# A change to a kernel

A Trainium2 kernel in raw Bass. Each change is traced through the code before it is run; then its result is given, and at the end why.

## The inputs

From the reference program:

~~~python
kernel_name = 'mk_decoder_postln_d1_seqx_r4_5ae26f'
~~~

The reference program's inputs, by name, type and shape:

~~~text
x: float32 [16, 112, 256]
ctx_768: float32 [16, 375, 192]
L0_attn_Wq: float32 [256, 256]
L0_attn_Wk: float32 [256, 64]
L0_attn_Wv: float32 [256, 64]
L0_attn_Wo: float32 [256, 256]
L0_xattn_Wq: float32 [256, 1024]
L0_xattn_Wk: float32 [192, 1024]
L0_xattn_Wv: float32 [192, 1024]
L0_xattn_Wout: float32 [1024, 256]
L0_xattn_bout: float32 [256]
L0_ffn_W1: float32 [1024, 256]
L0_ffn_b1: float32 [1024]
L0_ffn_W2: float32 [256, 1024]
L0_ffn_b2: float32 [256]
~~~

## The kernel

This version passes the check below. Parts that the changes do not touch are left out, as marked.

~~~python
from contextlib import ExitStack
import concourse.bass as bass
from concourse import mybir
F32 = mybir.dt.float32
F16 = mybir.dt.float16
ALU = mybir.AluOpType
ACT = mybir.ActivationFunctionType
AX = mybir.AxisListType
P = 128
NB, T, D = 16, 112, 256
NT = NB * T
NH_S, NG, DH_S = 16, 4, 16
NJ = NH_S // NG
DPAD = 32
SC, CD = 375, 192
NKEY = NB * SC
NH, DH = 8, 128
# ... lines 18 to 20 left out
WSCALE = 32.0
# ... lines 22 to 26 left out
QB = 256
NQB = NT // QB
QT = QB // P
KC = GT * P
QC = 448
NQC = NT // QC
# ... lines 33 to 35 left out
SIM_SCALE = 1.5 * DH ** -0.5
LIFT = 5.545177444479562 / SIM_SCALE
WA_Q, WA_K, WA_V = 0, NJ * P, NJ * P + P
WA_N = WA_V + NG * DH_S
CH = 1000
W12 = D * FF // P
WP = W12 // 4
# ... lines 43 to 51 left out
def build(nc, xT, x, WA, Wo, ctxT, Wq, Wk, Wv, Wout, bout, W1T, b1, W2T, b2, o_dram, out):
    with ExitStack() as top:
# ... lines 54 to 56 left out
        def at(off, name, shape, dt):
            return nc.alloc_sbuf_tensor_at(name, shape, dt, offset=base + off)
        def sem(name):
            return top.enter_context(nc.semaphore(name))
        psum = top.enter_context(nc.psum_tensor("psum", [P, 8, 512], F32))
# ... lines 62 to 64 left out
        KREG = VREG2 + 18528
        VREG = KREG + 2 * NKP * 2
        VTAIL = VREG + 18528
        QREG = VTAIL + 5664
        RING = QREG + 2048
        EREG = RING + SLOTS * 4096
        RUN = EREG + (NEH + NEL) * 2048
        FOLD = RUN + 2048
        SMALL = FOLD + 1024
        assert SMALL + 1056 <= SBUF
        yT_hi = at(0, "yT_hi", [P, 2, NT], F16)
        yT_lo = at(7168, "yT_lo", [P, 2, NT], F16)
# ... lines 77 to 90 left out
        NRAW = len(raw)
# ... lines 92 to 98 left out
        s_raw, s_b2, s_bias = [sem(f"raw{r}") for r in range(NRAW)], sem("b2"), sem("bias")
        s_keep, s_back, s_late = sem("res_out"), sem("res_back"), sem("late_weights")
        s_wsave, s_pack = sem("w_saved"), sem("w_pack")
# ... lines 102 to 108 left out
        NTP = NT + 16
        x32 = at(KREG, "x32", [P, 2, NT], F32)
        wa32 = at(KREG + 14336, "wa32", [P, 2, WA_N], F32)
        wa_hi = at(KREG + 19968, "wa_hi", [P, 2, WA_N], F16)
        stage = [at(VREG + r * 8192, f"stage{r}", [P, 2, INNER], F32) for r in range(2)]
# ... lines 114 to 121 stand in the diff
        wo32 = [at(o, f"wo{i}", [P, D], F32) for i, o in enumerate((RING + 11 * 4096 + 3072, RING + 43392))]
        rden = at(FOLD, "rden", [P, 2, T], F32)
        mx = [at(FOLD + 896 + 32 * r, f"mx{r}", [T, 2, 8], F16) for r in range(2)]
        low_rows = at(FOLD + 960, "low_rows", [P, 1], F32)
        neg16 = at(FOLD + 992, "neg16", [T, T], F16)
        ones48 = at(FOLD + 1216, "ones48", [T, 3 * DH_S], F32)
        w1_32 = stage[0][:, :, :].rearrange("p k n -> p (k n)")
        wout32 = stage[1][:, :, :].rearrange("p k n -> p (k n)")
        wsplit = at(VREG2, "wsplit", [P, 2, W12], F16)
        w2_32 = at(VREG2 + 8192, "w2_32", [P, W12], F32)
        t12 = at(VREG + 8192, "t12", [P, 2, W12], F16)
        below = at(VREG, "below", [P, W12], F16)
        ones = at(EREG + 15584, "ones", [P, P], F32)
        sum_p = at(FOLD + 1408, "sum_p", [P, 8], F32)
        scale, above_of, below_of = [at(FOLD + 1440 + 32 * i, n, [P, 2], F32)
                                     for i, n in enumerate(("scale", "above_of", "below_of"))]
        s_w1, s_w2, s_wout = sem("a_w1"), sem("a_w2"), sem("a_wout")
        s_abs, s_total, s_t, s_tern, s_wl = sem("a_abs"), sem("a_total"), sem("a_t"), sem("a_ternary"), sem("a_wout_lo")
        s_tsave = sem("a_late_saved")
# ... lines 141 to 152 stand in the diff
        l_n, l_t, l_hi, l_lo = [sem("l_" + n) for n in ("n", "t", "hi", "lo")]
        st_full, st_hi, st_free = sem("st_full"), sem("st_hi"), sem("st_free")
        NORMS = {11: (0, 1), 12: (2, 3), 13: (4, 5), 14: (6, 7), 15: (8, 9)}
        STATS = {8: 0, 10: 1, 13: 2}
        START = {b: [("k", b - 2)] for b in range(2, NB - 2)}
# ... lines 158 to 162 left out
            return sum(len(START[c]) for c in range(2, b)) + x
        def halves(n, src):
            return [(lambda st: st[:, 0, 0:n], src[0:P]), (lambda st: st[0:64, 1, 0:n], src[P:CD]),
                    (lambda st: st[64:P, 1, 0:n], src[P:CD])]
        tasks = [[(lambda st: st[:, :, 0:INNER], Wq.rearrange("(k p) n -> p k n", p=P))],
# ... lines 168 to 174 stand in the diff
        k_lo = at(KREG + NKP * 2, "k_lo", [P, NKP], F16)
        v_main = [at(o, f"v_main{i}", [P, MAIN_T, VW], F16) for i, o in enumerate((VREG, VREG2))]
        v_tail = at(VTAIL, "v_tail", [P, NKT - MAIN_T, VW], F16)
        q_hi = at(QREG, "qx_hi", [P, 2, QB], F16)
        q_lo = at(QREG + 1024, "qx_lo", [P, 2, QB], F16)
        ring = at(RING, "ring", [P, SLOTS, GT * QB], F32)
        e_hi = [at(EREG + i * 2048, f"e_hi{i}", [P, GT * QB], F16) for i in range(NEH)]
        e_lo = [at(EREG + (NEH + i) * 2048, f"e_lo{i}", [P, GT * QB], F16) for i in range(NEL)]
        run_max = at(RUN, "run_max", [P, GT * QB], F16)
        fold = at(FOLD, "fold", [P, 2 * QB], F16)
        row_max = at(SMALL, "row_max", [P, QT], F16)
        fold_t = at(14592, "fold_t", [P, 2, QT, P], F16)
# ... lines 187 to 189 left out
        s_lo_odd = sem("b_lo_odd")
        (s_qk, s_kept, s_max, s_sub, s_hi, s_exp, s_cast, s_lo, s_av, s_fold, s_bc, s_den, s_oev, s_olo, s_od,
         s_init) = [
            sem("b_" + n) for n in ("qk", "kept", "max", "sub", "hi", "exp", "cast", "lo", "av", "fold",
                                    "bc", "den", "oev", "olo", "od", "init")]
        s_side, s_half, s_free = sem("b_side"), sem("b_half"), sem("b_free")
        s_turned, s_row = sem("b_turned"), sem("b_row")
# ... lines 197 to 243 left out
        FIRST = (0, 4, 8, 12, NTL)
# ... lines 245 to 249 left out
        s_ident2 = sem("t_ident2")
# ... lines 251 to 275 left out
        (t_bias, t_tr, t_hi, t_lo, t_wp, t_n, t_cp, t_n3, t_add, t_nt, t_yh, t_yl, t_f1, t_ge, t_hh, t_hl, t_f2, t_add2,
         t_bn, t_bn2, t_ag, t_sq, t_ag3, t_sq3, t_shift,
         t_n3a, t_last, t_out) = [
            sem("t_" + n) for n in ("bias", "tr", "hi", "lo", "wp", "n", "cp", "n3", "add", "nt", "yh", "yl", "f1", "ge",
                                    "hh", "hl", "f2", "add2", "bn", "bn2", "ag", "sq", "ag3", "sq3", "shift", "n3a", "last",
                                    "out")]
        with nc.Block() as block:
            @block.tensor
            def _(pe):
                def scores(f, more, more_sides, s, qpar):
# ... lines 286 to 292 left out
                    for i in range(tiles_of(s)):
                        keys = slice((s * GT + i) * P, (s * GT + i + 1) * P)
                        for n, (k, q) in enumerate(((k_hi, q_hi), (k_hi, q_lo), (k_lo, q_hi))):
                            mm = pe.matmul(psum[:, 2 * (f % 2) + i // 2, (i % 2) * QB:(i % 2 + 1) * QB],
                                           lhsT=k[:, keys], rhs=q[:, qpar, :], start=(n == 0), stop=(n == 2))
                    mm.then_inc(s_qk, 1)
                def attend(f, more, more_sides):
# ... lines 300 to 311 left out
                    for i in range(tiles_of(s)):
                        tile = s * GT + i
                        last_tile = tile == NKT - 1
                        keys = slice(0, LAST_KEYS if last_tile else P)
                        for t in range(QT):
                            cols = slice(i * QB + t * P, i * QB + (t + 1) * P)
                            out_t = psum[:, 4 + n % 2, O_AT[t]:O_AT[t] + OW]
                            if t == 0:
                                pe.matmul(psum[:, 4 + n % 2, 0:VW], lhsT=e_hi_f[keys, cols], rhs=v_f[keys, i, :],
                                          start=(s == 0 and i == 0), stop=False)
                            else:
                                pe.matmul(out_t, lhsT=e_hi_f[keys, cols], rhs=v_f[keys, i, 0:OW],
                                          start=False, stop=False)
                                pe.matmul(out_t[:, 0:DH], lhsT=e_hi_f[keys, cols], rhs=v_f[keys, i, OW:VW],
                                          start=False, stop=False)
# ... lines 327 to 358 stand in the diff
                                       lhsT=qs[:, 2 * r + jj, batch_tokens(b, P)], rhs=kb_hi[:, :, batch_tokens(b)],
                                       start=True, stop=True)
                    mm.then_inc(h_s, 1)
                def scores_turned(b, r):
# ... lines 363 to 374 stand in the diff
                        for j in range(NJ):
                            col = (j % 2) * NG + 2 * r + gg
                            mm = pe.matmul(psum[:, 2 + gg, j * T:(j + 1) * T],
                                           lhsT=mx[b % 2][:, j // 2, col:col + 1].broadcast_to([T, P]),
                                           rhs=neg16[:, :], start=False, stop=(j == NJ - 1))
# ... lines 380 to 387 stand in the diff
                                i = ((b * NG + g) * 2 + 1 - jp) * DH_S
                                lhsT = vs[:, i:i + 2 * DH_S] if half == 0 else \
                                    ones48[:, (1 - jp) * DH_S:(3 - jp) * DH_S]
                                w = prob[(2 * b + g // 2) % 3][:, g % 2, :, :].rearrange(
                                    "p (jj jp) t -> p jp jj t", jp=2)[:, jp]
                                mm = pe.matmul(psum[g * DPAD:(g + 1) * DPAD, 4, half * 2 * T:(half + 1) * 2 * T]
                                               .rearrange("p (jj t) -> p jj t", jj=2), lhsT=lhsT, rhs=w,
                                               start=(jp == 0), stop=(jp == 1), tile_position=(0, g * DPAD))
                    mm.then_inc(h_av, 1)
                def project(b):
                    pe.wait_ge(h_nrm, b + 1)
                    if b:
                        pe.wait_ge(h_add, b)
                    for jj in range(2):
                        mm = pe.matmul(psum[0:T, 5, 0:D], lhsT=attT[:, jj, :], rhs=wo32[jj][:, :],
                                       start=(jj == 0), stop=(jj == 1))
                    mm.then_inc(h_wop, 1)
                def norm_transposes(b):
# ... lines 406 to 408 left out
                    for k in range(2):
                        mm = pe.transpose(psum[:, 6, k * T:(k + 1) * T], res[:, b, k * P:(k + 1) * P],
                                          ident[0:T, 0:T])
                    mm.then_inc(l_t, 1)
                def key_product(bank, h, c):
                    whi, wlo, wshi, wslo = [wpack[h % 2][:, 4 + j, :] for j in range(4)]
                    n = cols_of_keys(c)
                    for x, (w, y) in enumerate(((whi, ctx_hi), (whi, ctx_lo), (wlo, ctx_hi),
                                                (wshi, ctx_s), (wslo, ctx_s))):
                        mm = pe.matmul(psum[:, bank, 0:n], lhsT=w, rhs=y[:, c * KC:c * KC + n],
                                       start=(x == 0), stop=(x == 4))
                    return mm
                def value_product(bank, h, g):
                    whi, wlo, wshi, wslo = [wpack[h % 2][:, 8 + j, :] for j in range(4)]
                    for i in range(tiles_of(g)):
                        keys = slice((g * GT + i) * P, (g * GT + i + 1) * P)
                        for x, (y, w) in enumerate(((ctx_hi, whi), (ctx_hi, wlo), (ctx_lo, whi),
                                                    (ctx_s, wshi), (ctx_s, wslo))):
                            mm = pe.matmul(psum[:, bank, i * DH:(i + 1) * DH], lhsT=y[:, keys], rhs=w,
                                           start=(x == 0), stop=(x == 4))
                    return mm
                def query_product(bank, h, q0):
                    for x, (k, w, y) in enumerate([(k, w, y) for k in range(2) for w, y in (
                            (0, yT_hi), (0, yT_lo), (2, yT_hi))]):
                        mm = pe.matmul(psum[:, bank, 0:QB], lhsT=wpack[h % 2][:, w + k, :],
                                       rhs=y[:, k, q0:q0 + QB], start=(x == 0), stop=(x == 5))
                    return mm
                def cols_of_keys(c):
                    return tiles_of(c) * P
                def start_task(b, x):
                    what, index = START[b][x]
                    number = start_number(b, x)
                    if number:
                        pe.wait_ge(st_free, number)
                    if what == "k":
                        pe.wait_ge(s_staged, 3 + min(-(-(index + 1) * KC // CH), NKEY // CH))
                        key_product(7, 0, index).then_inc(st_full, 1)
                    else:
# ... lines 447 to 465 stand in the diff
                            weighted_v(b - 1)
                        if b == 8:
                            pe.wait_ge(s_abs, 9)
                            pe.matmul(psum[:, 6, 0:8], lhsT=ones[:, :], rhs=sum_p[:, :],
                                      start=True, stop=True).then_inc(s_total, 1)
# ... lines 471 to 476 stand in the diff
                            start_task(b, 0)
                        if b:
                            project(b - 1)
                        if norms:
                            norm_transposes(norms[1])
                        if b in START and len(START[b]) > 1:
                            start_task(b, 1)
                    weighted_v(NB - 1)
                def side(n, s, past, number):
                    what, index, h = side_of(n, s)
                    pe.wait_ge(s_free, number)
                    if what == "k":
                        mm = key_product(7, h, index)
                    elif what == "v":
                        if index == 0 and h >= 2:
                            pe.wait_ge(s_pack, past * 16 + (h - 1) * 16)
                        mm = value_product(7, h, index)
                    else:
                        mm = query_product(7, h, index % NQB * QB)
                    mm.then_inc(s_side, 1)
                def spread(n, n_at):
# ... lines 498 to 500 left out
                    for t in range(QT):
                        mm = pe.matmul(psum[:, 6, t * P:(t + 1) * P],
                                       lhsT=row_max[:, t:t + 1].broadcast_to([P, P]), rhs=ident16[:, :],
                                       start=True, stop=True)
                    mm.then_inc(s_bc, 1)
                def o_transposes(i):
# ... lines 507 to 512 left out
                    for h in range(NH):
                        mm = pe.transpose(psum[:, h // 4, (h % 4) * P:(h % 4 + 1) * P], raw[i % NRAW][:, h, :],
                                          ident2[:, :])
                    mm.then_inc(t_tr, 1)
                def o_project(i, heads=range(NH)):
# ... lines 518 to 527 left out
                    for h in heads:
                        for n, (o, w) in enumerate(((oT_hi, wout_hi), (oT_hi, wout_lo), (oT_lo, wout_hi))):
                            mm = pe.matmul(psum[:, bank_of_projection(p), (i % 2) * D:(i % 2 + 1) * D],
                                           lhsT=o[i % 2][:, h, :], rhs=w[:, h, :],
                                           start=(h == 0 and n == 0), stop=(h == NH - 1 and n == 2))
                    if heads[-1] == NH - 1:
                        mm.then_inc(t_wp, 1)
                def n_transposes(p):
# ... lines 536 to 541 left out
                    for r in range(2):
                        for k in range(2):
                            mm = pe.transpose(psum[:, 5, k * 2 * P + r * P:k * 2 * P + (r + 1) * P],
                                              norm2[(2 * p + r) % 4][:, k * P:(k + 1) * P], ident2[:, :])
                    mm.then_inc(t_nt, 1)
                def up(c, turns):
                    pe.wait_ge(t_yl, pairs_before(c + 1))
                    n_cols = columns(c)
                    for f in turns:
# ... lines 551 to 553 left out
                        for n, (k, y) in enumerate([(k, y) for k in range(2) for y in (yT_hi, yT_lo)]):
                            mm = pe.matmul(psum[:, 2 + turn % 3, 0:n_cols], lhsT=w1t[:, k, f * P:(f + 1) * P],
                                           rhs=y[:, k, FIRST[c] * P:FIRST[c] * P + n_cols],
                                           start=(n == 0), stop=(n == 3))
                        mm.then_inc(t_f1, 1)
                def down(p, tiles_of_pair=(0, 1)):
# ... lines 560 to 568 left out
                    for r in tiles_of_pair:
                        cols = slice((2 * p + r - FIRST[c]) * P, (2 * p + r - FIRST[c] + 1) * P)
                        for n, (f, y) in enumerate([(f, y) for f in range(NF) for y in (hT_hi, hT_lo)]):
                            if r == 0 and y is hT_hi:
                                pe.wait_ge(t_hl, c * NF + f + 1)
                            mm = pe.matmul(output_of(2 * p + r), lhsT=y[c % 2][:, f, cols], rhs=w2t[:, f, :],
                                           start=(n == 0), stop=(n == 2 * NF - 1))
                        if r == 1 or p == 6:
                            mm.then_inc(t_f2, 1)
# ... lines 578 to 608 left out
                for i, (f, n, s) in enumerate(steps()[0:LEAD]):
                    if i < 2:
                        pe.wait_ge((h_mx, h_exp)[i], 2 * NB)
                    if (n, s) == (-1, 10):
                        pe.wait_ge(l_lo, NB)
# ... lines 614 to 662 left out
            def _(a):
                def keep_scores(f):
# ... lines 665 to 671 left out
                    a.activation(ring[:, f % SLOTS, 0:n], pair(f)[:, 0:n], ACT.Copy).then_inc(s_kept, 1)
                def exp_half(f):
# ... lines 674 to 677 left out
                    a.activation(e_hi[f % NEH][:, 0:n], ring[:, f % SLOTS, 0:n], ACT.Exp,
                                 scale=SIM_SCALE).then_inc(s_hi, 1)
                def exp_full(f):
# ... lines 681 to 684 left out
                    a.activation(slot, slot, ACT.Exp, scale=SIM_SCALE).then_inc(s_exp, 1)
                def high_half(n, s, number):
                    what, index, h = side_of(n, s)
# ... lines 688 to 690 left out
                    elif what == "k":
                        cols = slice(index * KC, index * KC + tiles_of(index) * P)
# ... lines 693 to 699 left out
                    a.activation(dst, src, ACT.Copy, scale=1 / WSCALE).then_inc(s_half, 1)
                def store_output(n):
# ... lines 702 to 704 left out
                    for t in range(QT):
                        a.activation(o_buf[:, t, :], psum[:, 4 + n % 2, O_AT[t]:O_AT[t] + DH], ACT.Copy,
                                     scale=o_den[:, t:t + 1]).then_inc(s_oev, 1)
                def split_weights():
                    a.wait_ge(s_wa, 16)
                    for k in range(2):
                        a.activation(wa_hi[:, k, 0:WA_V].rearrange("p (m u d) -> p m u d", u=2, d=DH_S),
                                     wa32[:, k, 0:WA_V].rearrange("p (m e) -> p m e", e=DPAD)[:, :, 0:DH_S]
                                     .unsqueeze(2).broadcast_to([P, NJ * NG + NG, 2, DH_S]),
# ... lines 714 to 728 stand in the diff
                    u = 2 * b + r
                    a.wait_ge(h_st, u + 1)
                    if u >= 3:
                        a.wait_ge(h_av, (u - 3) // 2 + 1)
                    a.activation(prob[u % 3][:, :, :, :].rearrange("p g j t -> p g (j t)"), psum[0:T, 2:4, 0:NJ * T],
                                 ACT.Exp, scale=DH_S ** -0.5).then_inc(h_exp, 1)
                def roots(i):
                    of = rstd[:, 4 * i:4 * i + 4]
                    a.wait_ge(s_agg, 6 * i + 5)
                    a.activation(of, of, ACT.Sqrt).then_inc(s_sq, 1)
                def norm_high(b):
                    a.wait_ge(l_t, b + 1)
                    a.activation(yT_hi[:, :, batch_tokens(b)],
                                 psum[:, 6, 0:2 * T].rearrange("p (k t) -> p k t", k=2),
                                 ACT.Copy).then_inc(l_hi, 1)
                def start_task(b, x):
                    what, index = START[b][x]
                    a.wait_ge(st_full, start_number(b, x) + 1)
                    if what == "q":
                        dst, src = q_hi[:, index, :], psum[:, 7, 0:QB]
                    else:
                        n = tiles_of(index) * P
                        dst, src = k_hi[:, index * KC:index * KC + n], psum[:, 7, 0:n]
# ... lines 752 to 759 stand in the diff
                        norms = NORMS[b] if b in NORMS else ()
                        exp_weights(b, 0)
                        if b - 1 in STATS:
                            roots(STATS[b - 1])
                        exp_weights(b, 1)
# ... lines 765 to 772 left out
                def o_high(i):
# ... lines 774 to 776 left out
                    a.activation(oT_hi[i % 2][:, :, :].rearrange("p (c h) t -> p c (h t)", c=2), psum[:, 0:2, :],
                                 ACT.Copy).then_inc(t_hi, 1)
                def second_root(c):
                    of = inv2[:, FIRST[c]:FIRST[c + 1]]
                    a.wait_ge(t_ag, FIRST[c + 1] + 2 * c + 1)
                    a.activation(of, of, ACT.Sqrt).then_inc(t_sq, 1)
                def third_root(c):
                    of = inv3[:, FIRST[c]:FIRST[c + 1]]
                    a.wait_ge(t_ag3, FIRST[c + 1] + 2 * c + 1)
                    a.activation(of, of, ACT.Sqrt).then_inc(t_sq3, 1)
                def n_high(p):
                    a.wait_ge(t_nt, p + 1)
                    a.activation(yT_hi[:, :, 2 * p * P:2 * (p + 1) * P],
                                 psum[:, 5, :].rearrange("p (k t) -> p k t", k=2), ACT.Copy).then_inc(t_yh, 1)
# ... lines 791 to 833 left out
                def third_norms(c):
                    a.wait_ge(t_shift, c)
                    for i in tiles(c):
                        a.activation(res2[:, i, :], res2[:, i, :], ACT.Identity, bias=shift3[:, i:i + 1],
                                     scale=inv3[:, i:i + 1]).then_inc(t_n3a, 1)
# ... lines 839 to 873 left out
            def _(v):
# ... lines 875 to 899 left out
                def subtract(f):
# ... lines 901 to 904 left out
                    v.scalar_tensor_tensor(slot, slot, LIFT, psum[:, 6, 0:QB].unsqueeze(1).broadcast_to([P, t, QB]),
                                           ALU.add, ALU.subtract).then_inc(s_sub, 1)
# ... lines 907 to 911 left out
                def add_low(n):
                    v.wait_ge(s_oev, n * QT + QT)
                    v.scalar_tensor_tensor(o_buf[:, 0, :], psum[:, 4 + n % 2, OW:VW], o_den[:, 0:1], o_buf[:, 0, :],
                                           ALU.mult, ALU.add).then_inc(s_olo, 1)
                def low_weights(f):
# ... lines 917 to 919 left out
                    v.tensor_tensor(e_lo[f % NEL][:, 0:n], ring[:, f % SLOTS, 0:n], e_hi[f % NEH][:, 0:n],
                                    ALU.subtract).then_inc(s_lo_odd, 1)
                def low_half(n, s, halves):
                    what, index, h = side_of(n, s)
                    v.wait_ge(s_half, halves)
                    if what == "q":
                        ins = low_part(q_hi[:, index % 2, :], q_lo[:, index % 2, :], psum[:, 7, 0:QB])
                    elif what == "k":
                        cols = slice(index * KC, index * KC + tiles_of(index) * P)
                        ins = low_part(k_hi[:, cols], k_lo[:, cols], psum[:, 7, 0:tiles_of(index) * P])
                    else:
                        t = tiles_of(index)
                        group = v_of(h, index)
                        ins = low_part(group[:, :, 0:DH], group[:, :, OW:VW],
                                       psum[:, 7, 0:t * DH].rearrange("p (g d) -> p g d", g=t))
                    ins.then_inc(s_free, 1)
# ... lines 936 to 943 stand in the diff
                    v.wait_ge(s_split, 3)
                    for k in range(2):
                        for u in range(2):
                            lo, hi = [t[:, k, 0:WA_V].rearrange("p (m u d) -> p u m d", u=2, d=DH_S)[:, u]
                                      for t in (wa_lo, wa_hi)]
                            v.scalar_tensor_tensor(
                                lo, wa32[:, k, 0:WA_V].rearrange("p (m e) -> p m e", e=DPAD)[:, :, 0:DH_S],
                                WSCALE, hi, ALU.mult, ALU.subtract).then_inc(s_split, 1)
                    v.scalar_tensor_tensor(wa_lo[:, :, WA_V:WA_N], wa32[:, :, WA_V:WA_N], WSCALE,
                                           wa_hi[:, :, WA_V:WA_N], ALU.mult, ALU.subtract).then_inc(s_split, 1)
                def mask():
                    v.wait_ge(s_const, 1)
                    v.tensor_reduce(low_rows[:, :], ident[:, :].rearrange("p (g e) -> p g e", e=DPAD)[:, :, DH_S:DPAD],
# ... lines 957 to 979 stand in the diff
                    if b >= 2:
                        v.wait_ge(h_st, 2 * b - 2)
                    v.tensor_reduce(mx[b % 2][:, r, :].rearrange("p (j g) -> p j g", j=2),
                                    psum[0:T, maxima_bank(u):maxima_bank(u) + 2, 0:NG * T].rearrange(
                                        "p j (g t) -> p j g t", g=NG),
                                    AX.X, ALU.max).then_inc(h_mx, 1)
                def normalise(b):
                    out_t = [psum[:, 4, half * 2 * T:(half + 1) * 2 * T].rearrange("p (jj t) -> p jj t", jj=2)
                             for half in range(2)]
                    v.wait_ge(h_av, b + 1)
                    if b:
                        v.wait_ge(h_nrm, b)
# ... lines 992 to 995 left out
                    v.tensor_tensor(attT[:, :, :], out_t[0], rden[:, :, :], ALU.mult).then_inc(h_nrm, 1)
                def residual(b):
                    v.wait_ge(h_wop, b + 1)
                    v.tensor_tensor(res[:, b, :], psum[0:T, 5, 0:D], res[:, b, :], ALU.add).then_inc(h_add, 1)
                    v.wait_ge(h_add, b + 1)
                    v.bn_stats(stats[:, b, :], res[:, b, :]).then_inc(h_bn, 1)
                def statistics(i):
# ... lines 1003 to 1006 left out
                    of = slice(4 * i, 4 * i + 4)
                    v.tensor_scalar(rstd[:, of], meanvar[:, of, 1], LN_EPS, None, ALU.add).then_inc(s_agg, 1)
                def inverse(i):
                    of = rstd[:, 4 * i:4 * i + 4]
                    v.wait_ge(s_sq, i + 1)
                    v.reciprocal(of, of).then_inc(s_agg, 1)
                    v.wait_ge(s_agg, 6 * i + 6)
                def norm_low(b):
                    v.wait_ge(l_hi, b + 1)
                    v.tensor_tensor(yT_lo[:, :, batch_tokens(b)],
                                    psum[:, 6, 0:2 * T].rearrange("p (k t) -> p k t", k=2),
                                    yT_hi[:, :, batch_tokens(b)], ALU.subtract).then_inc(l_lo, 1)
                def start_task(b, x):
                    what, index = START[b][x]
# ... lines 1021 to 1023 left out
                    else:
                        n = tiles_of(index) * P
                        cols = slice(index * KC, index * KC + n)
# ... lines 1027 to 1033 left out
                def thresholds():
# ... lines 1035 to 1037 left out
                                    AX.X, ALU.add).then_inc(s_t, 1)
                    v.wait_ge(s_t, 1)
                    v.tensor_scalar(scale[:, :], sum_p[:, 0:2], 1.0 / (D * FF), 1e-8,
                                    ALU.mult, ALU.max).then_inc(s_t, 1)
                    v.wait_ge(s_t, 2)
                    v.tensor_scalar(above_of[:, :], scale[:, :], 0.5, None, ALU.mult).then_inc(s_t, 1)
# ... lines 1044 to 1061 stand in the diff
                            maxima(b + 1, 0)
                        if b - 1 in STATS:
                            inverse(STATS[b - 1])
                        if b:
                            normalise(b - 1)
                        if b == 8:
# ... lines 1068 to 1073 stand in the diff
                            start_task(b, 0)
                        if b:
                            residual(b - 1)
                        if norms:
                            norm_low(norms[1])
                        if b in START and len(START[b]) > 1:
# ... lines 1080 to 1085 left out
                def o_low(i):
                    v.wait_ge(t_hi, i + 1)
                    v.tensor_tensor(oT_lo[i % 2][:, :, :].rearrange("p (c h) t -> p c (h t)", c=2), psum[:, 0:2, :],
                                    oT_hi[i % 2][:, :, :].rearrange("p (c h) t -> p c (h t)", c=2),
                                    ALU.subtract).then_inc(t_lo, 1)
                def first_residual(p):
                    of = res2[:, 2 * p:2 * p + 2, :]
                    v.wait_ge(t_bias, 2 * p + 2)
                    v.wait_ge(t_wp, 2 * p + 2)
                    v.scalar_tensor_tensor(of, psum[:, bank_of_projection(p), :].rearrange("p (i d) -> p i d", i=2),
                                           1 / WSCALE, of, ALU.mult, ALU.add).then_inc(t_add, 1)
# ... lines 1097 to 1106 left out
                def second_norms(c):
                    of = inv2[:, FIRST[c]:FIRST[c + 1]]
                    v.wait_ge(t_sq, c + 1)
                    v.reciprocal(of, of).then_inc(t_ag, 1)
                    v.wait_ge(t_ag, FIRST[c + 1] + 2 * c + 2)
                    for i in tiles(c):
# ... lines 1113 to 1115 left out
                        v.tensor_scalar(norm2[i % 4][:, :], res2[:, i, :], mean2[:, i, 0:1], inv2[:, i:i + 1],
                                        ALU.subtract, ALU.mult).then_inc(t_n, 1)
                def n_low(p):
                    of = slice(2 * p * P, 2 * (p + 1) * P)
                    v.wait_ge(t_yh, p + 1)
                    v.tensor_tensor(yT_lo[:, :, of], psum[:, 5, :].rearrange("p (k t) -> p k t", k=2),
                                    yT_hi[:, :, of], ALU.subtract).then_inc(t_yl, 1)
                def hidden_low(c, turns):
                    n_cols = columns(c)
                    for f in turns:
# ... lines 1126 to 1129 left out
                        v.tensor_tensor(hT_lo[c % 2][:, f, 0:n_cols], h32[turn % 3][:, 0:n_cols],
                                        hT_hi[c % 2][:, f, 0:n_cols], ALU.subtract).then_inc(t_hl, 1)
                def second_residual(p):
                    of = res2[:, 2 * p:2 * p + 2, :]
# ... lines 1134 to 1153 left out
                def third_inverse(c):
                    of = inv3[:, FIRST[c]:FIRST[c + 1]]
                    v.wait_ge(t_sq3, c + 1)
                    v.reciprocal(of, of).then_inc(t_ag3, 1)
                    if c in (1, 2):
                        v.wait_ge(t_ag3, FIRST[c + 1] + 2 * c + 2)
                        v.scalar_tensor_tensor(shift3[:, FIRST[c]:FIRST[c + 1]], mean3[:, FIRST[c]:FIRST[c + 1], 0], -1.0,
                                               of, ALU.mult, ALU.mult).then_inc(t_shift, 1)
                def last_norms():
                    v.wait_ge(t_ag3, NTL + 8)
                    for i in tiles(3):
                        v.tensor_scalar(res2[:, i, :], res2[:, i, :], mean3[:, i, 0:1], inv3[:, i:i + 1],
                                        ALU.subtract, ALU.mult).then_inc(t_last, 1)
# ... lines 1167 to 1263 left out
            def _(g):
# ... lines 1265 to 1279 left out
                def third_norms():
                    g.wait_ge(t_ag3, FIRST[1] + 2)
                    for i in tiles(0):
                        g.tensor_scalar(res2[:, i, :], res2[:, i, :], mean3[:, i, 0:1], inv3[:, i:i + 1],
                                        ALU.subtract, ALU.mult).then_inc(t_n3, 1)
                run = chain(g, s_g)
                run(g.memset(ident[:, :], 0.0))
                g.affine_select(out=ident[:, :], in_=ident[:, :], compare_op=ALU.not_equal, fill=1.0,
# ... lines 1288 to 1294 stand in the diff
                g.memset(ones48[:, DH_S:2 * DH_S], 1.0).then_inc(s_prep, 1)
                g.wait_ge(s_prep, 1)
                for c in (7, 11):
                    run(g.memset(wall[64:P, :, c, :], 0.0))
                loaded = [0, 0]
                for i, task in enumerate(tasks):
# ... lines 1301 to 1334 left out
                g.tensor_tensor(wsplit[:, 1, :], wout32, wsplit[:, 0, :], ALU.subtract).then_inc(s_wl, 1)
                g.wait_ge(s_wl, 1)
                def norms(i):
                    g.wait_ge(s_agg, 6 * i + 6)
                    for b in range(4 * i, 4 * i + 4):
                        g.tensor_scalar(res[:, b, :], res[:, b, :], meanvar[:, b, 0:1], rstd[:, b:b + 1],
                                        ALU.subtract, ALU.mult).then_inc(l_n, 1)
                g.wait_ge(s_t, 4)
                for i, (w32, temp) in enumerate(((w1_32, t12[:, 1, :]), (w2_32[:, :], below[:, :]))):
                    for x in range(4):
                        of = slice(x * WP, (x + 1) * WP)
                        run(g.tensor_scalar(t12[:, i, of], w32[:, of], above_of[:, i:i + 1], None, ALU.is_gt))
                        run(g.tensor_scalar(temp[:, of], w32[:, of], below_of[:, i:i + 1], None, ALU.is_lt))
                        g.tensor_tensor(t12[:, i, of], t12[:, i, of], temp[:, of], ALU.subtract).then_inc(s_tern, 1)
# ... lines 1349 to 1356 left out
                for f in range(NF_ALL):
# ... lines 1358 to 1376 left out
                    g.tensor_tensor(e_lo[f % NEL][:, 0:n], slot, e_hi[f % NEH][:, 0:n],
                                    ALU.subtract).then_inc(s_lo, 1)
# ... lines 1379 to 1389 left out
            def _(sp):
                sp.dma_start(wa32[:, :, :], WA.rearrange("(k p) n -> p k n", p=P)).then_inc(s_wa, 16)
                for c in range(NQC):
                    cols = slice(c * QC, (c + 1) * QC)
                    sp.dma_start(x32[:, :, cols], xT[:, cols].rearrange("(k p) t -> p k t", p=P)).then_inc(s_x[c], 16)
                for i, task in enumerate(tasks):
# ... lines 1396 to 1399 left out
                    if i == 1:
                        for g in range(NG):
                            for jj in range(2):
                                row = (2 * g + jj) * DPAD
                                sp.dma_start(wo32[jj][g * DPAD:(g + 1) * DPAD, :],
                                             Wo[row:row + DPAD, :]).then_inc(s_wo, 16)
# ... lines 1406 to 1516 left out
~~~

## The check

Each version is built for the chip and then run in the instruction-level simulator with its race detector on. The run must end, and the outputs must be finite and agree with the reference within bounds. A version can fail by a data race, a semaphore race, a deadlock, NaN or inf, wrong values, a read of memory that it has not written, or a refusal by the build. The simulator fills memory that was never written with NaN and refuses most reads of bytes that still belong to an earlier tile.

## Change 1, to the kernel above

~~~diff
--- before.py
+++ after.py
@@ -114,8 +114,8 @@
         prob = [at(o, f"prob{i}", [T, 2, NJ, T], F32)
                 for i, o in enumerate((VREG + 16384, VREG + 19968, EREG + 12000))]
         qs = at(RING, "qs", [P, NJ, NTP], F16)
-        kb_hi, kb_lo = [at(RING + 4 * NTP * 2 * i, n, [P, NG, NTP], F16)
-                        for i, n in ((1, "kb_hi"), (2, "kb_lo"))]
+        kb_hi = at(RING + 4 * NTP * 2, "kb_hi", [P, NG, NTP], F16)
+        kc_hi, kc_lo = [at(RING + (8 + i) * NTP * 2, n, [P, NTP], F16) for i, n in enumerate(("kc_hi", "kc_lo"))]
         vs = at(EREG, "vs", [T, (NB * NG * 2 + 1) * DH_S], F32)
         wa_lo = at(EREG + 8288, "wa_lo", [P, 2, WA_N], F16)
         attT = at(EREG + 11104, "attT", [P, 2, T], F32)
@@ -141,12 +141,15 @@
         SUMS = {6: 0, 7: 1}
         assert VREG + 23552 <= QREG and RING + 12 * NTP * 2 <= RING + 43392 and NTP * 24 <= 43392
         s_x, s_wa, s_wo, s_res = [sem(f"a_x{c}") for c in range(NQC)], sem("a_wa"), sem("a_wo"), sem("a_res")
-        s_xh, s_xs = sem("a_xh"), sem("a_xs")
+        s_xh, s_xa, s_xs = sem("a_xh"), sem("a_xa"), sem("a_xs")
         s_stage = [sem(f"a_stage{r}") for r in range(2)]
         s_staged = sem("a_staged")
         s_const, s_g, s_prep, s_zero, s_split = sem("a_const"), sem("a_g"), sem("a_prep"), sem("a_zero"), sem("a_split")
         s_mask = sem("a_mask")
-        s_pj, s_ph, s_pl = sem("a_pj"), sem("a_ph"), sem("a_pl")
+        s_pj, s_ph, s_pl, s_kd = sem("a_pj"), sem("a_ph"), sem("a_pl"), sem("a_kd")
+        s_vj, s_v = sem("a_vj"), sem("a_v")
+        def rows_of(c):
+            return (NJ, 0, 1, 2, 3) if c < NQC - 1 else (NJ, 2, 3, 0, 1)
         (h_s, h_mx, h_st, h_exp, h_av, h_rd, h_nrm, h_wop, h_add, h_bn) = [
             sem("h_" + n) for n in ("s", "mx", "st", "exp", "av", "rd", "nrm", "wop", "add", "bn")]
         s_agg, s_sq = sem("l_agg"), sem("l_sq")
@@ -168,7 +171,9 @@
                  halves(INNER, Wk), halves(INNER, Wv)]
         tasks += [halves(CH, ctxT[:, c * CH:(c + 1) * CH]) for c in range(NKEY // CH)]
         def maxima_bank(u):
-            return 6 if u == 1 else 0
+            return 6 if u < 2 else 0
+        def values_bank(i):
+            return (5, 7)[i]
         def batch_tokens(b, n=T):
             return slice(b * T, b * T + n)
         k_hi = at(KREG, "k_hi", [P, NKP], F16)
@@ -327,32 +332,49 @@
                             mm = pe.matmul(out_t, lhsT=e_lo_f[keys, cols], rhs=v_f[keys, i, 0:OW],
                                            start=False, stop=last_tile and t == QT - 1)
                     mm.then_inc(s_av, 1)
-                def splits():
-                    return enumerate([(k, wt, xt) for k in range(2) for wt, xt in (
-                        (wa_hi, yT_hi), (wa_hi, yT_lo), (wa_lo, yT_hi))])
+                def chunk_products(c, j, pairs, first, last):
+                    cols = slice(c * QC, (c + 1) * QC)
+                    w = slice(WA_Q + j * P, WA_Q + (j + 1) * P)
+                    for n, (k, (wt, xt)) in enumerate([(k, p) for p in pairs for k in range(2)]):
+                        mm = pe.matmul(psum[:, j, 0:QC], lhsT=wt[:, k, w], rhs=xt[:, k, cols],
+                                       start=first and n == 0, stop=last and n == 2 * len(pairs) - 1)
+                    return mm
+                def project_first():
+                    rows = rows_of(0)
+                    pe.wait_ge(s_split, 3)
+                    pe.wait_ge(s_xh, 1)
+                    for j in rows[0:3]:
+                        chunk_products(0, j, [(wa_hi, yT_hi)], True, False)
+                    pe.wait_ge(s_xs, 1)
+                    for j in rows[0:3]:
+                        chunk_products(0, j, [(wa_hi, yT_lo)], False, False)
+                    pe.wait_ge(s_split, 8)
+                    for j in rows[0:3]:
+                        chunk_products(0, j, [(wa_lo, yT_hi)], False, True).then_inc(s_pj, 1)
+                    for j in rows[3:5]:
+                        chunk_products(0, j, [(wa_hi, yT_hi), (wa_hi, yT_lo), (wa_lo, yT_hi)], True,
+                                       True).then_inc(s_pj, 1)
                 def project_chunk(c):
-                    cols = slice(c * QC, (c + 1) * QC)
                     pe.wait_ge(s_xs, c + 1)
-                    for j in (NJ, 0, 1, 2, 3):
-                        if c:
-                            pe.wait_ge(s_pl, (c - 1) * 9 + (4 if j == NJ else 6 + j))
-                        w = slice(WA_Q + j * P, WA_Q + (j + 1) * P)
-                        for n, (k, wt, xt) in splits():
-                            mm = pe.matmul(psum[:, j, 0:QC], lhsT=wt[:, k, w], rhs=xt[:, k, cols],
-                                           start=(n == 0), stop=(n == 5))
-                        mm.then_inc(s_pj, 1)
+                    for j in rows_of(c):
+                        pe.wait_ge(s_pl, (c - 1) * 5 + rows_of(c - 1).index(j) + 1)
                         if j == NJ:
-                            if c:
-                                pe.wait_ge(s_pl, (c - 1) * 9 + 5)
-                            for i in range(QC // T):
-                                for n, (k, wt, xt) in splits():
-                                    mm = pe.matmul(psum[0:T, 5, i * 64:(i + 1) * 64],
-                                                   lhsT=xt[:, k, batch_tokens(4 * c + i)],
-                                                   rhs=wt[:, k, WA_V:WA_N], start=(n == 0), stop=(n == 5))
-                            mm.then_inc(s_pj, 1)
+                            pe.wait_ge(s_kd, c * 4)
+                        chunk_products(c, j, [(wa_hi, yT_hi), (wa_hi, yT_lo), (wa_lo, yT_hi)], True,
+                                       True).then_inc(s_pj, 1)
+                def project_values(half):
+                    if half == 1:
+                        pe.wait_ge(h_mx, 2)
+                    for i in range(8):
+                        for n, (k, wt, xt) in enumerate([(k, wt, xt) for k in range(2) for wt, xt in (
+                                (wa_hi, yT_hi), (wa_hi, yT_lo), (wa_lo, yT_hi))]):
+                            mm = pe.matmul(psum[0:T, values_bank(half), i * 64:(i + 1) * 64],
+                                           lhsT=xt[:, k, batch_tokens(8 * half + i)],
+                                           rhs=wt[:, k, WA_V:WA_N], start=(n == 0), stop=(n == 5))
+                    mm.then_inc(s_vj, 1)
                 def self_scores(b, r):
                     u = 2 * b + r
-                    if u >= 2:
+                    if u >= 1:
                         pe.wait_ge(h_mx, u)
                     for jj in range(2):
                         mm = pe.matmul(psum[:, maxima_bank(u) + jj, 0:NG * T].rearrange("p (g t) -> p g t", g=NG),
@@ -363,12 +385,12 @@
                     u = 2 * b + r
                     if u:
                         pe.wait_ge(h_exp, u)
-                    for n, kb in enumerate((kb_hi, kb_lo)):
+                    for n, kc in enumerate((kc_hi, kc_lo)):
                         for gg in range(2):
                             g = 2 * r + gg
                             of = slice(g * DPAD, (g + 1) * DPAD)
                             pe.matmul(psum[:, 2 + gg, 0:NJ * T].rearrange("p (j t) -> p j t", j=NJ),
-                                      lhsT=kb[of, g, batch_tokens(b, P)], rhs=qs[of, :, batch_tokens(b)],
+                                      lhsT=kc[of, batch_tokens(b, P)], rhs=qs[of, :, batch_tokens(b)],
                                       start=(n == 0), stop=False, tile_position=(g * DPAD, 0))
                     pe.wait_ge(h_mx, 2 * b + 2)
                     for gg in range(2):
@@ -380,8 +402,7 @@
                     mm.then_inc(h_st, 1)
                 def weighted_v(b):
                     pe.wait_ge(h_exp, 2 * b + 2)
-                    if b:
-                        pe.wait_ge(h_nrm, b)
+                    pe.wait_ge(*(h_nrm, b) if b else (s_v, 2))
                     for half in range(2):
                         for jp in range(2):
                             for g in range(NG):
@@ -447,19 +468,24 @@
                         pe.wait_ge(l_lo, -(-(index + 1) * QB // T))
                         query_product(7, 0, index * QB).then_inc(st_full, 1)
                 def self_attention():
-                    pe.wait_ge(s_split, 8)
-                    for c in range(NQC):
-                        project_chunk(c)
-                    pe.wait_ge(s_pl, 9 * NQC - 2)
+                    project_first()
+                    project_chunk(1)
                     self_scores(0, 0)
-                    pe.wait_ge(s_pl, 9 * NQC)
+                    project_chunk(2)
                     self_scores(0, 1)
+                    project_chunk(3)
                     pe.wait_ge(s_mask, 3)
                     pe.wait_ge(s_wo, 128)
                     pe.wait_ge(s_prep, 1)
                     for b in range(NB):
                         norms = NORMS[b] if b in NORMS else ()
+                        if b == 0:
+                            pe.wait_ge(s_pl, 5 * NQC - 2)
                         scores_turned(b, 0)
+                        if b == 0:
+                            project_values(0)
+                            pe.wait_ge(s_pl, 5 * NQC)
+                            pe.wait_ge(s_kd, 4 * NQC)
                         if b + 1 < NB:
                             self_scores(b + 1, 0)
                         if b:
@@ -471,6 +497,8 @@
                         scores_turned(b, 1)
                         if b + 1 < NB:
                             self_scores(b + 1, 1)
+                        if b == 0:
+                            project_values(1)
                         if norms:
                             norm_transposes(norms[0])
                         if b in START:
@@ -714,15 +742,20 @@
                                      ACT.Copy, scale=WSCALE).then_inc(s_split, 1)
                     a.activation(wa_hi[:, :, WA_V:WA_N], wa32[:, :, WA_V:WA_N], ACT.Copy,
                                  scale=WSCALE).then_inc(s_split, 1)
+                def high_x(c):
+                    cols = slice(c * QC, (c + 1) * QC)
+                    a.wait_ge(s_x[c], 16)
+                    a.activation(yT_hi[:, :, cols], x32[:, :, cols], ACT.Copy).then_inc(s_xa, 1)
                 def evacuate_chunk(c):
                     cols = slice(c * QC, (c + 1) * QC)
-                    a.wait_ge(s_pj, c * 6 + 1)
+                    a.wait_ge(s_pj, c * 5 + 1)
+                    a.activation(kc_hi[:, cols], psum[:, NJ, 0:QC], ACT.Copy, scale=1 / WSCALE).then_inc(s_ph, 1)
                     for g in range(NG):
                         of = slice(g * DPAD, (g + 1) * DPAD)
                         a.activation(kb_hi[of, g, cols], psum[of, NJ, 0:QC], ACT.Copy,
-                                     scale=1 / WSCALE).then_inc(s_ph, 1)
-                    for j in range(NJ):
-                        a.wait_ge(s_pj, c * 6 + j + 3)
+                                     scale=1 / WSCALE).then_inc(s_kd, 1)
+                    for i, j in enumerate(rows_of(c)[1:]):
+                        a.wait_ge(s_pj, c * 5 + i + 2)
                         a.activation(qs[:, j, cols], psum[:, j, 0:QC], ACT.Copy,
                                      scale=low_rows[:, 0:1]).then_inc(s_ph, 1)
                 def exp_weights(b, r):
@@ -752,8 +785,10 @@
                     a.activation(dst, src, ACT.Copy, scale=1 / WSCALE).then_inc(st_hi, 1)
                 def self_attention():
                     split_weights()
+                    for c in range(1, NQC):
+                        high_x(c)
                     a.wait_ge(s_mask, 2)
-                    a.wait_ge(s_zero, 4)
+                    a.wait_ge(s_zero, 5)
                     for c in range(NQC):
                         evacuate_chunk(c)
                     for b in range(NB):
@@ -936,8 +971,9 @@
                 def split_x(c):
                     cols = slice(c * QC, (c + 1) * QC)
                     v.wait_ge(s_x[c], 16)
-                    v.tensor_copy(yT_hi[:, :, cols], x32[:, :, cols]).then_inc(s_xh, 1)
-                    v.wait_ge(s_xh, c + 1)
+                    if c == 0:
+                        v.tensor_copy(yT_hi[:, :, cols], x32[:, :, cols]).then_inc(s_xh, 1)
+                    v.wait_ge(*(s_xa, c) if c else (s_xh, 1))
                     v.tensor_tensor(yT_lo[:, :, cols], x32[:, :, cols], yT_hi[:, :, cols],
                                     ALU.subtract).then_inc(s_xs, 1)
                 def split_weights():
@@ -957,23 +993,23 @@
                                     AX.XY, ALU.add).then_inc(s_mask, 1)
                     v.wait_ge(s_mask, 1)
                     v.tensor_scalar(low_rows[:, :], low_rows[:, :], 1 / WSCALE, None, ALU.mult).then_inc(s_mask, 1)
+                def negative():
                     v.tensor_scalar(neg16[:, :], ident[0:T, 0:T], -1.0, None, ALU.mult).then_inc(s_mask, 1)
                 def evacuate_chunk(c):
                     cols = slice(c * QC, (c + 1) * QC)
-                    for g in range(NG):
-                        of = slice(g * DPAD, (g + 1) * DPAD)
-                        v.wait_ge(s_ph, c * 8 + g + 1)
-                        v.scalar_tensor_tensor(kb_lo[of, g, cols], psum[of, NJ, 0:QC], 1 / WSCALE,
-                                               kb_hi[of, g, cols], ALU.mult, ALU.subtract).then_inc(s_pl, 1)
-                    v.wait_ge(s_pj, c * 6 + 2)
-                    v.tensor_scalar(vs[:, 0:NB * NG * DPAD].rearrange("t (b g e) -> t b g e", b=NB, g=NG)
-                                    [:, c * 4:c * 4 + 4, :, DH_S:DPAD],
-                                    psum[0:T, 5, 0:256].rearrange("p (b g d) -> p b g d", b=4, g=NG),
-                                    1 / WSCALE, None, ALU.mult).then_inc(s_pl, 1)
-                    for j in range(NJ):
-                        v.wait_ge(s_ph, c * 8 + NG + j + 1)
+                    v.wait_ge(s_ph, c * 5 + 1)
+                    v.scalar_tensor_tensor(kc_lo[:, cols], psum[:, NJ, 0:QC], 1 / WSCALE, kc_hi[:, cols],
+                                           ALU.mult, ALU.subtract).then_inc(s_pl, 1)
+                    for i, j in enumerate(rows_of(c)[1:]):
+                        v.wait_ge(s_ph, c * 5 + i + 2)
                         v.scalar_tensor_tensor(qs[:, j, cols], psum[:, j, 0:QC], 1 / WSCALE,
                                                qs[:, j, cols], ALU.mult, ALU.subtract).then_inc(s_pl, 1)
+                def evacuate_values(half):
+                    v.wait_ge(s_vj, half + 1)
+                    v.tensor_scalar(vs[:, 0:NB * NG * DPAD].rearrange("t (b g e) -> t b g e", b=NB, g=NG)
+                                    [:, half * 8:half * 8 + 8, :, DH_S:DPAD],
+                                    psum[0:T, values_bank(half), 0:512].rearrange("p (b g d) -> p b g d", b=8, g=NG),
+                                    1 / WSCALE, None, ALU.mult).then_inc(s_v, 1)
                 def maxima(b, r):
                     u = 2 * b + r
                     v.wait_ge(h_s, u + 1)
@@ -1044,18 +1080,22 @@
                     v.tensor_scalar(below_of[:, :], scale[:, :], -0.5, None, ALU.mult).then_inc(s_t, 1)
                 def self_attention():
                     v.memset(ones[:, :], 1.0).then_inc(s_abs, 1)
-                    v.memset(kb_hi[:, :, :].bitcast(F32), 0.0).then_inc(s_zero, 1)
                     mask()
                     split_x(0)
                     split_weights()
-                    for c in range(1, NQC):
-                        split_x(c)
-                    v.wait_ge(s_zero, 4)
-                    for c in range(NQC):
-                        evacuate_chunk(c)
+                    split_x(1)
+                    negative()
+                    evacuate_chunk(0)
+                    split_x(2)
+                    evacuate_chunk(1)
+                    split_x(3)
+                    maxima(0, 0)
+                    evacuate_chunk(2)
+                    maxima(0, 1)
+                    evacuate_chunk(3)
+                    v.wait_ge(s_zero, 5)
+                    evacuate_values(0)
                     v.wait_ge(s_res, 16)
-                    maxima(0, 0)
-                    maxima(0, 1)
                     for b in range(NB):
                         norms = NORMS[b] if b in NORMS else ()
                         if b + 1 < NB:
@@ -1068,6 +1108,8 @@
                             thresholds()
                         if b + 1 < NB:
                             maxima(b + 1, 1)
+                        if b == 0:
+                            evacuate_values(1)
                         if norms:
                             norm_low(norms[0])
                         if b in START:
@@ -1288,7 +1330,9 @@
                                 base=0, pattern=[[-1, P]], channel_multiplier=1).then_inc(s_const, 1)
                 g.wait_ge(s_const, 1)
                 run(g.tensor_copy(ident16[:, :], ident[:, :]))
-                g.memset(kb_lo[:, :, :].bitcast(F32), 0.0).then_inc(s_zero, 1)
+                g.memset(kb_hi[:, :, :].bitcast(F32), 0.0).then_inc(s_zero, 1)
+                for t in (kc_hi, kc_lo):
+                    g.memset(t[:, NT:NTP], 0.0).then_inc(s_zero, 1)
                 g.memset(qs[:, :, NT:NTP], 0.0).then_inc(s_zero, 1)
                 g.memset(vs[:, :], 0.0).then_inc(s_zero, 1)
                 run(g.memset(ones48[:, :], 0.0))
~~~

### Trace

1. The hunks in order.
- Tiles: `kb_lo` goes; `kc_hi`, `kc_lo` `[P, NTP]` F16 arrive at RING+28928 and RING+32544.
- Semaphores: `s_xa`, `s_kd`, `s_vj`, `s_v` are new; `rows_of` puts the last chunk in order 4,2,3,0,1.
- `maxima_bank` gives 6 for u=0 and 1; `values_bank` gives 5, then 7.
- PE: `project_first`, a new `project_chunk`, `project_values`; `scores_turned` reads `kc`; `weighted_v(0)` waits `s_v` 2; self-scores move between chunks.
- ACT: `high_x` for c=1..3; `evacuate_chunk` writes `kc_hi` (s_ph), four `kb_hi` blocks (s_kd), then the `qs` rows.
- DVE: `split_x` copies only c=0; `negative`, a shorter `evacuate_chunk` and `evacuate_values` are interleaved with maxima.
- Pool: memsets `kb_hi` and the tails of `kc_hi`, `kc_lo`.

2. Tiles. NTP = 1808, so one row is 3616 bytes. `kb_hi` covers RING+14464..28928, `kc_hi` 28928..32544, `kc_lo` 32544..36160. `wo32` starts at RING+43392. No overlap and no growth.

3. Zeroing. Pool increments `s_zero` for `kb_hi` (1), two kc tails (3), `qs` (4), `vs` (5). ACT waits 5 before any `kb_hi` write, and DVE waits 5 before `vs`. Does DVE write `kc_lo` or `qs` before the zeroing? `evacuate_chunk(0)` waits `s_ph`, which ACT raises only after 5; the tails are also disjoint columns. Batch 15 reads columns 1680:1808, and 1792:1808 are the memset tails. Closed.

4. Splitting x. Chunk 0: DVE increments `s_xh` to 1. For c=1, 2, 3 DVE waits `s_xa` 1, 2, 3, and ACT's `high_x` produces exactly these after its own `s_x[c]` wait. PE waits only `s_xs` c+1, which follows DVE's wait on `s_xa`, so `yT_hi` is ordered too. Other users of `s_xh` in left-out lines cannot be checked.

5. Weights. ACT raises `s_split` by 2+1 = 3; DVE waits 3 and adds 4+1, total 8. Can PE's wait of 3 be met by DVE? DVE does not increment below 3. `project_first` uses `wa_hi` after 3 and `wa_lo` after 8. The three open groups lie in banks 4, 0, 1. Each starts with n=0 of the hi product and stops on n=1 of the wa_lo product; separate banks keep their has_written bits apart. Rows 2, 3 run whole.

6. Chunk counts. s_pj, s_ph and s_pl are 5 per chunk. For c=1, row 4 waits `s_pl` 1 and `s_kd` 4; rows 0..3 wait 2..5. For c=3 the order is 4,2,3,0,1: row 2 waits 10+4, row 3 10+5, row 0 10+2, row 1 10+3, matching chunk 2's order. ACT waits s_pj 1, then 2..5 in the same row list; DVE waits s_ph likewise. A DVE finish implies ACT finished that row, while the extra `kb_hi` reads of bank 4 are covered by `s_kd` before PE overwrites it.

7. Does bank 4 collide between ACT and DVE? After `kc_hi` raises s_ph, DVE reads `psum[:, NJ, 0:QC]` on all partitions while ACT reads `psum[of, NJ, 0:QC]` for `kb_hi`. Nothing orders these. The old form kept DVE one quadrant behind ACT. The Trainium skill's PSUM page says read-read overlap of two engines in one bank × quadrant raises a collision on the chip. Both are reads, so no data order is violated; whether the check counts such a pair is not settled by the printed material. This remains open as a risk.

8. `self_scores(0, 0)` after chunk 1 reads `qs` columns 0:128 and `kb_hi` columns 0:112, all in chunk 0. `project_chunk(1)` already waited s_pl 5 and s_kd 4. It writes banks 6 and 7, untouched by rows 0..4. u=1 reuses banks 6, 7 after `h_mx` 1; u=2 uses banks 0, 1 after `h_mx` 2, `s_pl` 20 and `s_kd` 16. Later chunk writes hit other columns.

9. `scores_turned(0, 0)` writes banks 2 and 3. It waits s_pl 5*4-2 = 18, which is chunk 3's rows 4, 2, 3. DVE still reads only banks 0, 1 for rows 0, 1. Operand `kc[of, 0:128]` replaces `kb[of, g, ...]`: block g of `kb_hi` was the same bank-4 rows scaled the same, so values agree. Start partitions g*32 match `tile_position=(g * DPAD, 0)`. `neg16` is covered by s_mask 3: the reduce and scale give 2, which ACT needs, and `negative` gives 3.

10. Values. `project_values(0)` writes bank 5 at 8*64 = 512 fp32, exactly one bank; its inputs were waited through s_xs 4 and s_split 8. Groups are sequential with disjoint columns, so a later start clears only finished bits. `project_values(1)` writes bank 7 after `h_mx` 2, when both maxima reads are done. `evacuate_values(half)` waits `s_vj` half+1 and fills batches 0..7, then 8..15. `weighted_v(0)` waits s_v 2, so all of `vs` is ready. Bank 5's next writer, `project(0)`, comes after this wait, and so does bank 7's first `start_task` at b=2.

11. Do later tiles overwrite late-read weights? `project_values(1)` now reads `wa_hi` at KREG+19968 during b=0. The k writes into the KREG region start at b=2; DVE has waited `s_vj` 2 and ACT waits `st_full`, which follows PE's `s_v` wait. `wa_lo` ends at EREG+11104, exactly where `attT` begins. `yT_hi`/`yT_lo` are rewritten by norms from b=11.

12. Deadlock walk. DVE: split 0, weights, split 1, evacuate 0, split 2, evacuate 1, split 3, maxima(0,0), evacuate 2, maxima(0,1), evacuate 3, values 0. PE chunk 1 needs evacuate 0; scores(0,0) is free then; chunk 2 needs evacuate 1; scores(0,1) needs maxima(0,0), which needs only h_s 1; chunk 3 needs evacuate 2, which needs chunk 2 only. Turned scores need `h_mx` 2, reached before evacuate 3. `project_values(0)` then releases DVE. In b=0, DVE does maxima(1,0), maxima(1,1), values 1; PE does scores(1,0), turned(0,1) (h_exp 1 from ACT after its chunks), scores(1,1) with h_mx 3, then values 1. No cycle. `s_res` is raised by a load, and its issuing line is left out.

13. Weighing. Counts, banks, zeroing and values all close. The only standing risk is step 7, unordered reads of bank 4 by ACT and DVE, which cannot make a read/write race. The riskiest new access otherwise is `project_values(1)` into bank 7, closed by `pe.wait_ge(h_mx, 2)` and `(s_v, 2)`. The forecast is a pass, with a data race by bank conflict as the alternative.

Verdict before the run: it passes the check (chance of passing: 77 in 100).

### Result

The version failed with a data race.

~~~text
PsumBankConflict: PSUM bank conflict (core 0): DVE READ(psum) and the earlier Activation READ(psum) both use PSUM bank 4, partitions 0-31, and nothing orders them: the earlier instruction is Activation instruction #8 and engine DVE is only synchronized with Activation instructions through #7.
Prior Instruction I-22388 : ACT Activation out=[dt.float16@kb_hi_82_set:[[7232, 32], [1, 448]]] in=[dt.float32@psum_set+2048:[[4096, 32], [1, 448]], 0, 0.03125, 0] func=ActivationFunctionType.Copy  update:S[a_kd]++1
Current Instruction I-28193 : DVE TensorScalarPtr wait:S[a_ph]>=1 out=[dt.float16@kc_lo_84_set:[[1808, 128], [1, 448]]] in=[dt.float32@psum_set+2048:[[4096, 128], [1, 448]], 0.03125, dt.float16@kc_hi_83_set:[[1808, 128], [1, 448]]] op0=AluOpType.mult reverse0=False op1=AluOpType.subtract reverse1=False apply_transpose=False is_tensor_scalar_addr=False is_scalar_tensor_tensor=True is_tensor_tensor_scan=False negate_second_output=False  update:S[a_pl]++1
~~~

## Trying a fix

Step 7 found this. Bank 4 is `psum[:, NJ, 0:QC]`. The message's Activation #8 is the first `kb_hi` copy, `a_kd`; `a_ph` at 1 covers only #7, `kc_hi`. DVE's `kc_lo` read must also wait for the chunk's four `s_kd` increments.

~~~diff
--- before.py
+++ after.py
@@ -999,4 +999,5 @@
                     cols = slice(c * QC, (c + 1) * QC)
                     v.wait_ge(s_ph, c * 5 + 1)
+                    v.wait_ge(s_kd, (c + 1) * 4)
                     v.scalar_tensor_tensor(kc_lo[:, cols], psum[:, NJ, 0:QC], 1 / WSCALE, kc_hi[:, cols],
                                            ALU.mult, ALU.subtract).then_inc(s_pl, 1)
~~~

The added wait places DVE's read of bank 4 after all four `kb_hi` copies of its chunk, at counts 4, 8, 12 and 16. ACT raises them without waiting for DVE in that chunk, so no cycle appears, and later increments follow the counted ones. The `qs` rows already hand each bank over through `s_ph`. What remains is a fault hidden behind this one, perhaps in left-out lines that count `s_xh` or `s_ph`. Chance of passing: 85 in 100.

The patched version passed the check.

The run confirms that `v.wait_ge(s_kd, (c + 1) * 4)` orders the pair, and the check found no second fault behind it; the patched version was not run on a chip. It cures the fault for every chunk. It gives up the overlap of the `kc_lo` read with the `kb_hi` copies. The copies could instead take their input from `kc_hi` in SBUF, after a wait on `s_ph`.

## Why change 1 failed

The Trainium skill's PSUM page counts a ScalarE read against a VectorE read in one bank and quadrant as a collision. Before the change, `v.wait_ge(s_ph, c * 8 + g + 1)` followed the one ACT read of each quadrant of bank 4. By that page, an overlap on a chip raises `PSUM_COLLISION` (status 1004) and colliding reads mostly return wrong data.

The trace in hindsight. Step 7 found the exact pair, "Nothing orders these", and then left it as a risk because "whether the check counts such a pair is not settled". The page that it cites decides the case for the chip: it lists ScalarE-read with VectorE-read among the measured collisions. That no data order is violated does not make the pair harmless, since colliding readers can get wrong data.

Step 7 also had the decisive contrast. In the earlier form DVE touched a quadrant after ACT had finished with it, while the new read spans all four quadrants after one increment.

Step 13 then weighed the pair as something that "cannot make a read/write race" and forecast a pass. The unordered pair should have decided for a failure by a data race. The counts in steps 5 and 6 hold, and the patched version keeps them and passes with one more wait.

To carry over. When a change lets one engine read a PSUM bank several times but signals another engine after the first read, check that every remaining read is ordered against the other engine's access, by bank and quadrant. A ScalarE read and a VectorE read of the same bank and quadrant conflict when nothing orders them.
